# A change to a kernel

A Trainium2 kernel in raw Bass. Each change is traced through the code before it is run; then its result is given, and at the end why.

## The inputs

From the reference program:

~~~python
kernel_name = 'mk_decoder_postln_d2_seqx_r8_653d2b'
~~~

The reference program's inputs, by name, type and shape:

~~~text
x: float32 [4, 256, 256]
ctx_512: float32 [4, 256, 64]
L0_attn_q_a_w: float32 [256, 192]
L0_attn_q_a_ln_w: float32 [192]
L0_attn_q_b_w: float32 [192, 6144]
L0_attn_kv_a_w: float32 [256, 128]
L0_attn_kv_a_ln_w: float32 [64]
L0_attn_kv_b_w: float32 [64, 8192]
L0_attn_o_w: float32 [4096, 256]
L0_xattn_Wq: float32 [64, 64]
L0_xattn_Wk: float32 [64, 64]
L0_xattn_gamma_raw: float32 []
L0_ffn_Wr: float32 [256, 7]
L0_ffn_br: float32 [7]
L0_ffn_gate_bias: float32 [7]
L0_ffn_Wup: float32 [7, 256, 256]
L0_ffn_bup: float32 [7, 256]
L0_ffn_Wgate: float32 [7, 256, 256]
L0_ffn_bgate: float32 [7, 256]
L0_ffn_Wdown: float32 [7, 256, 256]
L0_ffn_bdown: float32 [7, 256]
L0_ffn_Wsu: float32 [256, 256]
L0_ffn_bsu: float32 [256]
L0_ffn_Wsg: float32 [256, 256]
L0_ffn_bsg: float32 [256]
L0_ffn_Wsd: float32 [256, 256]
L0_ffn_bsd: float32 [256]
L1_attn_Wqkv: float32 [256, 768]
L1_attn_bqkv: float32 [768]
L1_attn_Wout: float32 [256, 256]
L1_attn_bout: float32 [256]
L1_xattn_W_k: float32 [64, 64]
L1_xattn_b_k: float32 [64]
L1_xattn_ln_gamma: float32 [256]
L1_xattn_ln_beta: float32 [256]
L1_ffn_w_gate: float32 [1024, 256]
L1_ffn_w_up: float32 [1024, 256]
L1_ffn_w_down: float32 [256, 1024]
~~~

## The kernel

This version passes the check below. Parts that the changes do not touch are left out, as marked.

~~~python
from contextlib import ExitStack
import numpy as np
import concourse.bass as bass
from concourse import mybir
F32 = mybir.dt.float32
F32R = mybir.dt.float32r
U32 = mybir.dt.uint32
I32 = mybir.dt.int32
ALU = mybir.AluOpType
ACT = mybir.ActivationFunctionType
P = 128
B, S, D = 4, 256, 256
T = B * S
NT = T // P
TB = S // P
DC = D // P
HALF = 512
NHALF = T // HALF
TH = HALF // P
CTX = 64
NH, QLR, KVLR, DR, DN, DV = 32, 192, 64, 64, 128, 128
KQ = QLR // 2
DQK = DN + DR
GH = 4
NG = NH // GH
NEG = -1.0e30
TOPK = int(S * 0.3)
E_ROUTED = 7
NE = E_ROUTED + 1
H1, HD1 = 16, 16
HS1 = 32
HEADS_PER_TILE = P // HD1
G1 = H1 // GH
HID = 1024
HT = HID // P
LN_EPS = 1e-5
class Queue:
    def __init__(self, sem):
        self.sem, self.count, self.todo, self.seen = sem, 0, [], {}
    def add(self, fn, *waits, signal=True):
        need = {}
        stack = list(waits)
        while stack:
            w = stack.pop()
            if w is None:
                continue
            if isinstance(w, list):
                stack.extend(w)
                continue
            sem, value = w
            if self.seen.get(id(sem), 0) < value:
                need[id(sem)] = (sem, max(value, need.get(id(sem), (sem, 0))[1]))
        for key, (sem, value) in need.items():
            self.seen[key] = value
        self.count += signal
        self.todo.append((list(need.values()), fn, signal))
        return (self.sem, self.count) if signal else None
    def play(self, eng):
        for waits, fn, signal in self.todo:
            for sem, value in waits:
                eng.wait_ge(sem, value)
            ins = fn(eng) if fn else None
            if signal:
                ins.then_inc(self.sem, 1)
class Slot:
    def __init__(self, t):
        self.t, self.free, self.taken = t, [], False
    def __setattr__(self, name, value):
        object.__setattr__(self, name, value)
        if name == "free":
            object.__setattr__(self, "taken", False)
class Ring:
    def __init__(self, slots):
        self.slots, self.at = slots, 0
    def next(self):
        s = self.slots[self.at % len(self.slots)]
        assert not s.taken, "its last user has not said when it is free"
        s.taken = True
        self.at += 1
        return s
class Pair:
    def __init__(self, hi, lo):
        self.hi, self.lo = hi, lo
    def __getitem__(self, key):
        return Pair(self.hi[key], self.lo[key])
def plain(ap):
    return ap.bitcast(F32)
def build(nc, a, out_dram):
    with ExitStack() as ctx:
        scope = [(ctx, "left")]
        def sb(name, shape, dt=F32):
            stack, side = scope[0]
            return stack.enter_context(nc.sbuf_tensor(name, shape, dt, side=side))
        def stage_memory(side="left"):
            stack = ctx.enter_context(ExitStack())
            scope[0] = (stack, side)
            return stack
        def last_so_far():
            return [(q.sem, q.count) for q in (pe, act, dve, pool)]
        def sem(name):
            return ctx.enter_context(nc.semaphore(name))
        def ring(name, n, shape, dt=F32):
            return Ring([Slot(sb(f"{name}{i}", shape, dt)) for i in range(n)])
        def pair(name, shape):
            return Pair(sb(name + "_hi", shape, F32R), sb(name + "_lo", shape, F32R))
        def pair_ring(name, n, shape):
            return Ring([Slot(pair(f"{name}{i}", shape)) for i in range(n)])
        pe, act, dve, pool, sp = (Queue(sem(n)) for n in ("pe_done", "act_done", "dve_done", "pool_done", "sp_done"))
        banks = [Slot(ctx.enter_context(nc.psum_tensor(f"bank{i}", [P, 512], F32))) for i in range(8)]
        loads = [0]
        def load(pairs, *waits):
            done = sem(f"load{loads[0]}")
            loads[0] += 1
            for n, (dst, src) in enumerate(pairs):
                sp.add(lambda e, dst=dst, src=src: e.dma_start(dst, src).then_inc(done, 16),
                       *(waits if n == 0 else ()), signal=False)
            return (done, 16 * len(pairs))
        def mm(out, terms, *waits, start=True, stop=True, shared=False, signal=True):
            passes = []
            for lhsT, rhs in terms:
                if isinstance(lhsT, Pair):
                    passes += [(lhsT.hi, rhs.hi), (lhsT.hi, rhs.lo), (lhsT.lo, rhs.hi)]
                else:
                    passes.append((lhsT, rhs))
            for n, (lhsT, rhs) in enumerate(passes):
                first, last = n == 0, n == len(passes) - 1
                token = pe.add(
                    lambda e, lhsT=lhsT, rhs=rhs, s=start and first, z=stop and last: nc.tensor.matmul(
                        out, lhsT, rhs, start=s, stop=z, skip_group_check=shared),
                    *(waits if first else ()), signal=signal and last)
            return token
        def transpose(out, in_, *waits, signal=False):
            rows = in_.shape[0]
            return pe.add(lambda e: nc.tensor.transpose(out, in_, ident[0:rows, 0:rows]), *waits, signal=signal)
        def act_op(out, in_, func, *waits, **kw):
            return act.add(lambda e: e.activation(out, in_, func, **kw), *waits)
        def ts(q, out, in0, s1, s2, op0, op1, *waits):
            if op1 is None:
                return q.add(lambda e: e.tensor_scalar(out, in0, s1, None, op0), *waits)
            return q.add(lambda e: e.tensor_scalar(out, in0, s1, s2, op0, op1), *waits)
        def tt(q, out, in0, in1, op, *waits):
            return q.add(lambda e: e.tensor_tensor(out, in0, in1, op), *waits)
        def stt(q, out, in0, s, in1, op0, op1, *waits):
            return q.add(lambda e: e.scalar_tensor_tensor(out=out, in0=in0, scalar=s, in1=in1, op0=op0, op1=op1),
                         *waits)
        def split_psum(dst, src, *waits):
            hi = act_op(dst.hi, src, ACT.Copy, *waits)
            lo = tt(dve, dst.lo, src, plain(dst.hi), ALU.subtract, hi, *waits)
            return [hi, lo]
        def split_sbuf(dst, src, *waits):
            hi = act_op(dst.hi, src, ACT.Copy, *waits)
            lo = tt(pool, dst.lo, src, plain(dst.hi), ALU.subtract, hi, *waits)
            return [hi, lo]
        background, ready = [], {}
        def advance():
            for task in list(background):
                try:
                    next(task)
                except StopIteration:
                    background.remove(task)
        def given(key):
            return ready[key]
        def need(key):
            while key not in ready:
                assert background, key
                advance()
            return ready[key]
        def pipeline(tasks):
            running, wait = [], 0
# ... lines 170 to 175 left out
                    if period:
                        break
                wait -= 1
                for task in list(running):
                    try:
                        next(task)
                    except StopIteration:
                        running.remove(task)
                advance()
        ident = sb("identity", [P, P])
        iota = sb("iota", [P, NE])
        x = sb("x", [P, NT, D])
        y = sb("y", [P, NT, D])
        xT = sb("xT_plain", [P, DC, T])
        xT_pair = pair("xT", [P, DC, T])
        qaT = xT_pair[0:KQ, :, :]
        ctxT = sb("ctxT", [CTX, T])
        adjacency = sb("adjacency", [P, NT, D])
        kv_tok = sb("kv_tok", [P, NT, CTX])
        kvT = sb("kvT", [CTX, T])
        p_ring = ring("probs", 8, [P, 2 * S])
        pT_ring = ring("probsT", 6, [P, 2 * S])
        soft_ring = ring("soft", 14, [P, 3, 2])
        RAW, SPLIT = GH * (QLR + 2 * KVLR + D) + 2 * GH * DR, 3 * DC * D
        raw_ring = ring("w_raw", 2, [P, RAW])
        w_ring = pair_ring("w_split", 2, [P, SPLIT])
        gate_col = sb("gate_col", [P, 4])
        w_router = pair("w_router", [P, DC, NE])
        w_router_in = sb("w_router_in", [P, DC, NE])
        router_rows = sb("router_rows", [P, 2, NE])
        b_down = sb("b_down", [NE, D])
# ... lines 207 to 210 left out
        rt_stat = ring("rt_stat", 3, [P, TB, NE])
        probs_e = sb("probs_e", [P, NT, NE])
        probs_eT_ring = ring("probs_eT", 2, [NE, S])
        stat_ring = ring("stat", 5, [P, 3, 2 * NT])
        bn_ring = ring("bn", 3, [P, NT, 8])
        b_qkv = sb("b_qkv", [P, 3 * D])
        w_out1 = sb("w_out1", [P, G1, D])
# ... lines 218 to 227 left out
        memory_heads0 = stage_memory()
        key_tok = sb("key_tok", [P, NT, KVLR + DR])
        ctx_pair_ring = pair_ring("ctx_pair", 2, [P, 2, S])
        memory0 = stage_memory()
        mask0 = sb("mask0", [P, S])
        rope0 = sb("rope0", [P, TB, 2, DR])
        keyT = sb("keyT", [P, T])
        qk_x = sb("qk_x", [CTX, 2, T])
        sim_ring = ring("sim", 2, [P, 3, S])
        best_ring = ring("best", 2, [P, 8])
        w_qk_x = sb("w_qk_x", [CTX, 2, CTX])
        w_kv_x = sb("w_kv_x", [CTX, CTX])
        kv_bias_col = sb("kv_bias_col", [CTX, 1])
        kv_bias_row = sb("kv_bias_row", [P, CTX])
        memory_front = stage_memory()
        w_down0 = sb("w_down0", [P, DC, QLR + KVLR + DR])
        q_ln = sb("q_ln", [KQ, 2])
        kv_ln = sb("kv_ln", [P, KVLR])
        low = sb("low", [P, NT, QLR + KVLR + DR])
        sums = sb("sums", [P, NHALF, 2, TH])
        square = sb("square", [P, 2, QLR])
        rope_tmp = sb("rope_tmp", [P, 2, NT, DR])
        l_xT = load([(xT[:, :, :], a["xT"].rearrange("(c p) t -> p c t", p=P))])
        l_low = load([(w_down0[:, :, 0:QLR], a["L0_attn_q_a_w"].rearrange("(c p) n -> p c n", p=P)),
                      (w_down0[:, :, QLR:], a["L0_attn_kv_a_w"].rearrange("(c p) n -> p c n", p=P))])
        raw0 = {}
        def raw_views(slot):
            t = slot.t
            cuts = np.cumsum([0, GH * QLR, GH * KVLR, 2 * GH * DR, GH * KVLR, GH * D])
            nope, k_lat, rot, v_lat, o = (slice(int(m), int(n)) for m, n in zip(cuts[:-1], cuts[1:]))
            return (t[:, nope].rearrange("p (h q) -> p h q", h=GH), t[:, k_lat].rearrange("p (h d) -> p h d", h=GH),
                    t[0:KQ, rot].rearrange("p (c h d) -> p c h d", c=2, h=GH),
                    t[:, v_lat].rearrange("p (h d) -> p h d", h=GH), t[:, o].rearrange("p (h n) -> p h n", h=GH))
        def load_group_weights(g):
            slot = raw_ring.next()
            nope, k_lat, rot, v_lat, o = raw_views(slot)
            h = slice(g * GH, (g + 1) * GH)
            w_q_in = load([(nope, a["w_nopeT"][:, h, :]), (k_lat, a["w_k_latT"][:, h, :])]
                          + [(rot[:, c, :, :], a["w_rot"][c * KQ:(c + 1) * KQ, h, :]) for c in range(2)], slot.free)
            w_v_in = load([(v_lat, a["w_v_latT"][:, h, :]), (o, a["w_o"][:, h, :])])
            raw0[g] = (slot, w_q_in, w_v_in)
        l_const = load([(mask0[:, :], a["mask0"]),
                        (rope0[:, :, :, :], a["rope0"]), (q_ln[:, :], a["q_ln"]),
                        (kv_ln[:, :], a["L0_attn_kv_a_ln_w"].partition_broadcast(P))])
        load_group_weights(0)
        l_ident = load([(ident[:, :], a["identity"])])
        l_x = load([(x[:, :, :], a["x"].rearrange("b (t p) d -> p (b t) d", p=P))])
        l_ctx = load([(ctxT[:, :], a["ctxT"])])
        l_x0 = load([(w_qk_x[:, 0, :], a["L0_xattn_WqT"]), (w_qk_x[:, 1, :], a["L0_xattn_WkT"]),
                     (gate_col[:, 0:1], a["gamma_raw"].partition_broadcast(P)),
                     (w_kv_x[:, :], a["L1_xattn_WkT"]), (kv_bias_col[:, :], a["L1_b_col"]),
                     (kv_bias_row[:, :], a["L1_xattn_b_k"].partition_broadcast(P))])
        load_group_weights(1)
        RSQRT_SEED, NEWTON_STEPS = float(0x5F3759DF), 3
        def rsqrt(v, n, eps, *waits, q=None):
            slot = stat_ring.next()
            ve, r, s = (slot.t[:, i, 0:n] for i in range(3))
            w_v = ts(dve, ve, v, eps, None, ALU.add, None, slot.free, *waits)
            w = ts(dve, r.bitcast(I32), ve.bitcast(I32), 1, None, ALU.logical_shift_right, None, w_v)
            w = ts(dve, r.bitcast(I32), r.bitcast(I32), -1.0, RSQRT_SEED, ALU.mult, ALU.add, w)
            for _ in range(NEWTON_STEPS):
                if q is pool:
                    w = tt(pool, s, r, r, ALU.mult, w)
                    w = tt(pool, s, s, ve, ALU.mult, w)
                    w = ts(pool, s, s, -0.5, 1.5, ALU.mult, ALU.add, w)
                    w = tt(pool, r, r, s, ALU.mult, w)
                else:
                    w = stt(dve, s, r, -0.5, r, ALU.mult, ALU.mult, w)
                    w = tt(dve, s, s, ve, ALU.mult, w)
                    w = stt(dve, r, s, 1.5, r, ALU.add, ALU.mult, w)
            return r, w, slot
        def statistics(src, tiles, *waits, eps=LN_EPS, q=None):
            n = len(tiles)
            bn = bn_ring.next()
            w = bn.free
            for i, t in enumerate(tiles):
                w = [dve.add(lambda e, i=i, t=t: e.bn_stats(bn.t[:, i, 0:6], src(t)), w, *waits)]
            last_stats = w
            for i, t in enumerate(tiles):
                w = [dve.add(lambda e, i=i: e.bn_aggr(bn.t[:, i, 6:8], bn.t[:, i, 0:6]), last_stats)]
            r, w_r, slot = rsqrt(bn.t[:, 0:n, 7], n, eps, w, q=q)
            return src, tiles, bn, r, slot, w_r
        def normalise(stats, dst):
            src, tiles, bn, r, slot, w_r = stats
            done = []
            for i, t in enumerate(tiles):
                done.append(ts(dve, dst(t), src(t), bn.t[:, i, 6:7], r[:, i:i + 1], ALU.subtract, ALU.mult, w_r))
            slot.free = bn.free = done[-1:]
            return done
        def down_projections():
            w_qn, w_key = [None] * NT, [None] * NT
            for h in range(NHALF):
                tiles = range(h * TH, (h + 1) * TH)
                w_copy, w_sq = [], None
                for t in tiles:
                    bank = banks[t]
                    w = mm(bank.t[:, 0:320], [(xT[:, c, t * P:(t + 1) * P], w_down0[:, c, :]) for c in range(DC)],
                           l_xT, l_low, bank.free)
                    w = (act_op(low[:, t, :], bank.t[:, 0:320], ACT.Copy, w) if t % 2 == 0 else
                         dve.add(lambda e, t=t, bank=bank: e.tensor_copy(low[:, t, :], bank.t[:, 0:320]), w))
                    bank.free = [w]
                    w_copy.append(w)
                    for i, (lo_, hi_) in enumerate(((0, QLR), (QLR, QLR + KVLR))):
                        part, total = low[:, t, lo_:hi_], sums[:, h, i, t - tiles[0]:t - tiles[0] + 1]
                        w_sq = dve.add(lambda e, part=part, i=i, total=total, n=hi_ - lo_: e.tensor_tensor_reduce(
                            out=square[:, i, 0:n], in0=part, in1=part, scale=1.0 / n, scalar=0.0,
                            op0=ALU.mult, op1=ALU.add, accum_out=total), w, w_sq)
                rot = low[:, tiles[0]:tiles[0] + TH, QLR + KVLR:].rearrange("p (b t) d -> p b t d", t=TB)
                cos_part, sin_part = (rope_tmp[:, i, tiles[0]:tiles[0] + TH, :].rearrange("p (b t) d -> p b t d", t=TB)
                                      for i in range(2))
                def row(j, lo_, hi_):
                    return rope0[:, :, j, lo_:hi_].unsqueeze(1).to_broadcast([P, TH // TB, TB, hi_ - lo_])
                hd = DR // 2
                wa = tt(pool, cos_part, rot, row(0, 0, DR), ALU.mult, w_copy, l_const)
                tt(pool, sin_part[:, :, :, 0:hd], rot[:, :, :, hd:DR], row(1, 0, hd), ALU.mult)
                wb = tt(pool, sin_part[:, :, :, hd:DR], rot[:, :, :, 0:hd], row(1, hd, DR), ALU.mult)
                key_rot = key_tok[:, tiles[0]:tiles[0] + TH, KVLR:].rearrange("p (b t) d -> p b t d", t=TB)
                w_rot = tt(pool, key_rot, cos_part, sin_part, ALU.add, wa, wb)
                r, w_r, slot = rsqrt(sums[:, h, :, :].rearrange("p a t -> p (a t)"), 2 * TH, 1e-6, w_sq)
                if h == NHALF - 1:
                    yield
                for i, t in enumerate(tiles):
                    w_qn[t] = act_op(low[:, t, 0:QLR], low[:, t, 0:QLR], ACT.Copy, w_r, w_copy[i], scale=r[:, i:i + 1])
                    w_lat = stt(dve, key_tok[:, t, 0:KVLR], low[:, t, QLR:QLR + KVLR], r[:, TH + i:TH + i + 1],
                                kv_ln[:, :], ALU.mult, ALU.mult, w_r, l_const, w_copy[i])
                    w_key[t] = [w_lat, w_rot]
                slot.free = [w_qn[tiles[-1]], w_lat]
            w_qaT, w_keyT = [], []
            for h in range(NHALF):
                tiles = range(h * TH, (h + 1) * TH)
                for c in range(2):
                    bank = banks[2 * c + h]
                    for i, t in enumerate(tiles):
                        w = transpose(bank.t[0:KQ, i * P:(i + 1) * P], low[:, t, c * KQ:(c + 1) * KQ],
                                      w_qn[t], l_ident, bank.free, signal=True)
                    cols = slice(h * HALF, (h + 1) * HALF)
                    src = bank.t[0:KQ, :]
                    w_hi = act_op(qaT.hi[:, c, cols], src, ACT.Copy, w, l_const, scale=q_ln[:, c:c + 1])
                    w_lo = stt(dve, qaT.lo[:, c, cols], src, q_ln[:, c:c + 1], plain(qaT.hi[:, c, cols]),
                               ALU.mult, ALU.subtract, w_hi)
                    bank.free = [w_lo]
                    w_qaT += [w_hi, w_lo]
                bank = banks[6 + h]
                for i, t in enumerate(tiles):
                    w = transpose(bank.t[:, i * P:(i + 1) * P], key_tok[:, t, :], w_key[t], bank.free, signal=True)
                w_keyT.append(act_op(keyT[:, h * HALF:(h + 1) * HALF], bank.t[:, :], ACT.Copy, w))
                bank.free = [w_keyT[-1]]
            ready["down"] = w_qaT, w_keyT, [w for k in w_key for w in k]
            yield
        group_weights = {}
        def prepare_group_weights(g):
            slot, w_q_in, w_v_in = raw0[g]
            nope, k_lat, rot, v_lat, o = raw_views(slot)
            dst = w_ring.next()
            n_q = 2 * GH * P
            w_q = Pair(*(t[0:KQ, 0:n_q].rearrange("p (c h d) -> p c h d", c=2, h=GH) for t in (dst.t.hi, dst.t.lo)))
            w_out = Pair(*(t[:, n_q:].rearrange("p (j n) -> p j n", n=D) for t in (dst.t.hi, dst.t.lo)))
            w_rot = split_sbuf(w_q[:, :, :, KVLR:], rot, w_q_in, dst.free)
            bank = trans.next()
            out = bank.t[0:KQ, :].rearrange("p (c h d) -> p c h d", c=2, h=GH)
            for c in range(2):
                for i in range(GH):
                    w = mm(out[:, c, i, :], [(nope[:, i, c * KQ:(c + 1) * KQ], k_lat[:, i, :])], w_q_in, bank.free)
            w_abs = split_psum(w_q[:, :, :, 0:KVLR], out, w, dst.free)
            bank.free = w_abs[-1:]
            yield
            bank = trans.next()
            for i in range(GH):
                half = i % 2
                w = mm(bank.t[half * KVLR:(half + 1) * KVLR, (i // 2) * D:(i // 2 + 1) * D],
                       [(v_lat[:, i, :], o[:, i, :])], w_v_in, bank.free, shared=True)
            w_vo = split_psum(w_out[:, :, :], bank.t[:, :].rearrange("p (j n) -> p j n", n=D), w, dst.free)
            bank.free = w_vo[-1:]
            slot.free = [w] + w_rot
            group_weights[g] = (dst, w_q, w_out, w_rot + w_abs, w_vo)
            if g + 2 < NG:
                load_group_weights(g + 2)
            else:
                load_expert(g + 2 - NG)
                if g + 2 == NG:
# ... lines 408 to 412 left out
        next(down)
        w_qaT, w_keyT, w_key = ready["down"]
        front_read = w_qaT + w_keyT + w_key
        memory_front.close()
        scope[0] = (memory0, "left")
        q_tok_ring = ring("q_tok", 3, [P, GH, P])
        rope_ring = ring("rope_buf", 2, [P, 2, GH, DR])
        qT_ring = ring("qT", 3, [P, GH, S])
        for r in (q_tok_ring, rope_ring, qT_ring):
            for slot in r.slots:
                slot.free = list(front_read)
        SCALE0 = float(DQK) ** -0.5
        def exponentials(bank, w_scores, regions, scale):
            p, st = p_ring.next(), soft_ring.next()
            top, total = st.t[:, 0, :], st.t[:, 1, :]
            w_top, w_exp = [], []
            for i, (cols, mask) in enumerate(regions):
                w_top.append(dve.add(lambda e, i=i, cols=cols, mask=mask: e.tensor_tensor_reduce(
                    out=p.t[:, cols], in0=bank.t[:, cols], in1=mask, scale=-scale, scalar=3.0e38,
                    op0=ALU.add, op1=ALU.min, accum_out=top[:, i:i + 1]), w_scores, p.free, st.free))
            bank.free = w_top[-1:]
            for i, (cols, _) in enumerate(regions):
                w_exp.append(act_op(p.t[:, cols], p.t[:, cols], ACT.Exp, w_top[i], bias=top[:, i:i + 1], scale=-1.0,
                                    accum_out=total[:, i:i + 1]))
            return p, st, regions, w_exp
        def normalised(front, engines):
            p, st, regions, w_exp = front
            inv = st.t[:, 2, :]
            w_inv = dve.add(lambda e: e.reciprocal(inv, st.t[:, 1, :]), w_exp)
            done = [ts(q, p.t[:, cols], p.t[:, cols], inv[:, i:i + 1], 1.0, ALU.mult, ALU.mult, w_inv)
                    for i, ((cols, _), q) in enumerate(zip(regions, engines))]
            st.free = done
            return p, done
        y_token = {}
        def attention_group(b, g):
            tiles = [TB * b + i for i in range(TB)]
            w_slot, w_q, w_out, w_q_done, w_out_done = group_weights[g]
            qT = qT_ring.next()
            q_toks = []
            pbanks = [proj.next() for _ in tiles]
            for i, t in enumerate(tiles):
                bank = pbanks[i]
                w = w_proj = mm(bank.t[:, :],
                       [(qaT[:, c, t * P:(t + 1) * P], w_q[:, c, :, :]) for c in range(2)],
                       w_q_done, w_qaT, bank.free)
                q, rp = q_tok_ring.next(), rope_ring.next()
                view = bank.t[:, :].rearrange("p (h d) -> p h d", d=P)
                lat, rot = view[:, :, 0:KVLR], view[:, :, KVLR:]
                hd = DR // 2
                cos = rope0[:, i, 0, :].unsqueeze(1).to_broadcast([P, GH, DR])
                sin_lo = rope0[:, i, 1, 0:hd].unsqueeze(1).to_broadcast([P, GH, hd])
                sin_hi = rope0[:, i, 1, hd:DR].unsqueeze(1).to_broadcast([P, GH, hd])
                w1 = tt(dve, rp.t[:, 0, :, :], rot, cos, ALU.mult, w, rp.free)
                tt(dve, rp.t[:, 1, :, 0:hd], rot[:, :, hd:DR], sin_lo, ALU.mult)
                w2 = tt(dve, rp.t[:, 1, :, hd:DR], rot[:, :, 0:hd], sin_hi, ALU.mult)
                w_rot = tt(pool, q.t[:, :, KVLR:], rp.t[:, 0, :, :], rp.t[:, 1, :, :], ALU.add, w1, w2, q.free)
                rp.free = [w_rot]
                w_lat = act_op(q.t[:, :, 0:KVLR], lat, ACT.Copy, w, w2, q.free)
                bank.free = [w_lat]
                q_toks.append((q, w_lat, w_rot))
            if g == NG - 1:
                xT_free[b] = [w_proj]
            to_expert = g + 2 - NG if b == B - 1 and g + 2 >= NG else None
            if to_expert is not None:
                for i in range(2):
                    split_expert(to_expert, i, w_proj)
            yield
            w_qT = []
            for i, (q, w_lat, w_rot) in enumerate(q_toks):
                bank = pbanks[i]
                for h in range(GH):
                    w = transpose(bank.t[:, h * P:(h + 1) * P], q.t[:, h, :], w_lat, w_rot, bank.free,
                                  signal=h == GH - 1)
                q.free = [w]
                w_qT.append(act_op(qT.t[:, :, i * P:(i + 1) * P], bank.t[:, :].rearrange("p (h s) -> p h s", s=P),
                                   ACT.Copy, w, qT.free))
                bank.free = [w_qT[-1]]
            yield
            fronts, probs = [], []
            keys = keyT[:, b * S:(b + 1) * S]
            for h in range(GH):
                bank = score.next()
                mm(bank.t[:, 0:S], [(qT.t[:, h, P:S], keys)], w_qT, w_keyT, bank.free, signal=False)
                w = mm(bank.t[:, S:S + P], [(qT.t[:, h, 0:P], keys[:, 0:P])])
                fronts.append(exponentials(bank, w, [(slice(0, S), mask0[:, :]), (slice(S, S + P), mask0[:, P:S])],
                                           SCALE0))
                if h == 1:
                    yield
            qT.free = [w]
            probs += [normalised(f, (pool, dve) if g == NG - 1 else (pool, pool)) for f in fronts[:2]]
            yield
            probs += [normalised(f, (pool, dve) if g == NG - 1 else (pool, pool)) for f in fronts[2:]]
            pTs = []
            for h, (p, w_p) in enumerate(probs):
                bank, pT = trans.next(), pT_ring.next()
                transpose(bank.t[:, 0:P], p.t[:, S:S + P], w_p, bank.free)
                transpose(bank.t[:, P:2 * P], p.t[:, 0:P])
                w = transpose(bank.t[:, 2 * P:3 * P], p.t[:, P:S], signal=True)
                p.free = [w]
                if h != 1:
                    w = act_op(pT.t[:, 0:3 * P], bank.t[:, 0:3 * P], ACT.Copy, w, pT.free)
                else:
                    w = dve.add(lambda e, pT=pT, bank=bank: e.tensor_copy(pT.t[:, 0:3 * P], bank.t[:, 0:3 * P]),
                                w, pT.free)
# ... lines 517 to 521 left out
            bank = pv_bank
            for h, (pT, w_pT) in enumerate(pTs):
                out = bank.t[(h % 2) * KVLR:(h % 2 + 1) * KVLR, (h // 2) * S:(h // 2 + 1) * S]
                mm(out, [(key_tok[:, tiles[0], 0:KVLR], pT.t[:, 0:S])], w_pT, w_key, bank.free,
                   stop=False, shared=True, signal=False)
                w = mm(out[:, P:S], [(key_tok[:, tiles[1], 0:KVLR], pT.t[:, S:S + P])], start=False, shared=True)
# ... lines 528 to 630 left out
        xT_free = [[] for _ in range(B)]
        def transpose_x(b, w_x, dst=None):
            bank = trans.next()
            for c in range(DC):
# ... lines 635 to 645 left out
        def x_tile(t):
            return x[:, t, :]
        def y_tile(t):
            return y[:, t, :]
# ... lines 650 to 670 left out
        def expert_views(t):
            return t[:, 0:3 * DC * D].rearrange("p (i c n) -> p i c n", i=3, c=DC)
        def load_expert(e):
            slot = raw_ring.next()
            view = expert_views(slot.t)
            names = (("L0_ffn_Wsu", "L0_ffn_Wsg", "L0_ffn_Wsd") if e == E_ROUTED else
                     ("L0_ffn_Wup", "L0_ffn_Wgate", "L0_ffn_Wdown"))
            srcs = [a[n] if e == E_ROUTED else a[n][e, :, :] for n in names]
            w_e_loaded[e] = (slot, load([(view[:, i, :, :], s.rearrange("(c p) n -> p c n", p=P))
                                         for i, s in enumerate(srcs)], slot.free))
# ... lines 681 to 695 left out
        def matrix_read(e, i, h, w):
            if h == NHALF - 1 and e + 2 < NE:
                split_expert(e + 2, i, w)
# ... lines 699 to 848 left out
        def load_qkv():
            slot = raw_ring.next()
            raw = slot.t[:, 0:3 * DC * D].rearrange("p (c n) -> p c n", c=DC)
            ready["qkv_in"] = (slot, raw, load([(raw, a["L1_attn_Wqkv"].rearrange("(c p) n -> p c n", p=P))],
                                               slot.free))
        def split_qkv():
            slot, raw, wl = ready["qkv_in"]
            dst = w_ring.next()
            w_qkv = Pair(*(t[:, :].rearrange("p (c n) -> p c n", c=DC) for t in (dst.t.hi, dst.t.lo)))
            got = split_sbuf(w_qkv[:, :, :], raw, wl, dst.free)
            slot.free = got
            ready["w_qkv"] = (dst, w_qkv, got)
            load_ffn(1)
        def load_attn1():
            z = pool.add(lambda e: e.memset(w_out1[:, :, :], 0.0))
            src = a["L1_attn_Wout"].rearrange("(g j r) n -> j r g n", j=GH, r=HD1)
            return load([(b_qkv[:, :], a["L1_attn_bqkv"].partition_broadcast(P)),
                         (b_out1[:, :], a["L1_attn_bout"].partition_broadcast(P)),
                         (mask1[:, :, :], a["mask1"]), (rope1[:, :, :, :], a["rope1"]),
                         (row_mask[:, :], a["row_mask"]),
                         (ln_rows[:, 0, :], a["L1_xattn_ln_gamma"].partition_broadcast(P)),
                         (ln_rows[:, 1, :], a["L1_xattn_ln_beta"].partition_broadcast(P))]
                        + [(w_out1[j * HS1:j * HS1 + HD1, :, :], src[j]) for j in range(GH)], z)
        qkv_ready = {}
        def project_qkv(b):
# ... lines 874 to 879 left out
            for i, t in enumerate(tiles):
# ... lines 881 to 888 left out
                hd = HD1 // 2
                def row(j, lo_, hi_):
                    return rope1[:, i, j, lo_:hi_].unsqueeze(1).to_broadcast([P, 2 * H1, hi_ - lo_])
                tt(dve, r1[:, :, 0:hd], qk[:, :, hd:HD1], row(1, 0, hd), ALU.mult, w_b, sin_part.free)
# ... lines 893 to 1019 left out
            def s_tile(t):
                return s.t[:, t - tiles[0], :]
# ... lines 1022 to 1048 left out
        MT = 2
        def ffn_views(t):
            n = 2 * DC * MT * P
            return (t[:, 0:n].rearrange("p (i c n) -> p i c n", i=2, c=DC),
                    t[:, n:n + MT * D].rearrange("p (m n) -> p m n", n=D))
        def load_ffn(u):
            slot = raw_ring.next()
            gu, dn = ffn_views(slot.t)
            m = u % (HT // MT) * MT
            cols = slice(m * P, (m + MT) * P)
            ffn_raw[u] = (slot, load([(gu[:, i, :, :], a[name].rearrange("(c p) n -> p c n", p=P)[:, :, cols])
                                      for i, name in enumerate(("w_gateT", "w_upT"))]
                                     + [(dn, a["w_downT"].rearrange("(m p) n -> p m n", p=P)[:, m:m + MT, :])],
                                     slot.free))
        NU = NHALF * HT // MT
# ... lines 1064 to 1122 left out
        def finish_ffn(h, w_y):
            stats = statistics(y_tile, range(h * TH, (h + 1) * TH), w_y, q=pool if h == 0 else None)
            yield
            store(h, normalise(stats, x_tile))
            yield
        stores = []
        def store(h, w_x):
            for i in range(2):
                done, b = sem(f"store{2 * h + i}"), 2 * h + i
                sp.add(lambda e, b=b, done=done: e.dma_start(
                    out_dram[b].rearrange("(t p) d -> p t d", p=P),
                    x[:, TB * b:TB * b + TB, :]).then_inc(done, 16), w_x[TB * (i + 1) - 1], signal=False)
                stores.append((done, 16))
        w_attn1_const = load_attn1()
# ... lines 1137 to 1152 left out
        def give(made, *waits):
            for r, filled in made:
                r.slots = filled.slots
                for slot in r.slots:
                    slot.free = list(waits)
        def experts_memory():
            assert "adjacency_done" in ready
            memory0.close()
            memory_experts.append(stage_memory("right"))
            give([(u_pair, pair_ring("u_pair", 2, [P, DC, HALF])), (g_pair, pair_ring("g_pair", 2, [P, DC, HALF]))],
                 *last_so_far())
            yield
        def heads1_memory():
            memory_heads0.close()
            stage_memory()
            read = last_so_far()
            give([(v_ring, ring("v_tok", 2, [P, TB, H1, HS1])), (q1_ring, ring("qT1", 2, [P, H1 // HEADS_PER_TILE, S])),
                  (k1_ring, ring("kT1", 2, [P, H1 // HEADS_PER_TILE, S])),
                  (q1m_ring, ring("q_masked", 2, [P, GH, S]))], *read)
            zeroed.extend(pool.add(lambda e, v=v: e.memset(v.t[...], 0.0), v.free) for v in v_ring.slots)
            yield
        def layer1_memory():
            memory_experts[0].close()
            stage_memory("right")
            give([(ctx1_ring, ring("ctx1", 2, [P, S])), (bi_ring, ring("bilinear", 2, [P, TB, S])),
                  (bi_stat, ring("bi_stat", 2, [P, 3, TB])), (outT_ring, ring("outT", 2, [CTX, S])),
                  (g1_pair, pair_ring("g1_pair", 2, [P, HALF]))], *last_so_far())
            yield
        def by_halves(e):
            return [(e, 0), (e + 1, 0), (e, 1), (e + 1, 1)]
# ... lines 1183 to 1202 left out
        for w in stores:
            sp.add(None, w, signal=False)
        block = ctx.enter_context(nc.Block())
        @block.sync
        def _(e):
            sp.play(e)
        @block.tensor
        def _(e):
            pe.play(e)
        @block.scalar
        def _(e):
            act.play(e)
        @block.vector
        def _(e):
            dve.play(e)
        @block.gpsimd
        def _(e):
            pool.play(e)
def rope_table(n, dim):
    inv = (1.0 / np.float32(10000.0) ** (np.arange(0, dim, 2, dtype=np.float32) / np.float32(dim))).astype(np.float32)
    angle = np.arange(n, dtype=np.float32)[:, None] * inv
    cos, sin = np.cos(angle).astype(np.float32), np.sin(angle).astype(np.float32)
    return np.stack([np.concatenate([cos, cos], 1), np.concatenate([-sin, sin], 1)], 1)
def constants():
    q, k = np.arange(P)[:, None], np.arange(S)[None, :]
    mask0 = np.where(k - P > q, np.float32(NEG), np.float32(0))
    rows = np.arange(S).reshape(TB, P).T
    mask1 = np.where(np.arange(S)[None, None, :] > rows[:, :, None], np.float32(-10000.0 * HD1 ** 0.5), np.float32(0))
    def by_tile(t):
        return np.ascontiguousarray(t.reshape(TB, P, *t.shape[1:]).swapaxes(0, 1))
    return {
        "identity": np.eye(P, dtype=np.float32),
        "mask0": mask0.astype(np.float32),
        "mask1": mask1.astype(np.float32),
        "rope0": by_tile(rope_table(S, DR)),
        "rope1": by_tile(rope_table(S, HD1)),
        "row_mask": (np.arange(P)[:, None] // HD1 == np.arange(HEADS_PER_TILE)[None, :]).astype(np.float32),
        "iota": np.broadcast_to(np.arange(NE, dtype=np.float32), (P, NE)).copy(),
    }
def layouts(w):
    q_b = w["L0_attn_q_b_w"].reshape(QLR, NH, DQK)
    kv_b = w["L0_attn_kv_b_w"].reshape(KVLR, NH, DN + DV)
    out = {
        "x": w["x"],
        "xT": w["x"].reshape(T, D).T,
        "ctxT": w["ctx_512"].reshape(T, CTX).T,
        "w_nopeT": q_b[:, :, :DN].transpose(2, 1, 0),
        "w_rot": q_b[:, :, DN:],
        "w_k_latT": kv_b[:, :, :DN].transpose(2, 1, 0),
        "w_v_latT": kv_b[:, :, DN:].transpose(2, 1, 0),
        "w_o": w["L0_attn_o_w"].reshape(NH, DV, D).transpose(1, 0, 2),
        "q_ln": w["L0_attn_q_a_ln_w"].reshape(2, KQ).T,
        "L0_xattn_WqT": w["L0_xattn_Wq"].T,
        "L0_xattn_WkT": w["L0_xattn_Wk"].T,
        "gamma_raw": w["L0_xattn_gamma_raw"].reshape(1),
        "L1_xattn_WkT": w["L1_xattn_W_k"].T,
        "L1_b_col": w["L1_xattn_b_k"].reshape(CTX, 1),
        "bsd_row": w["L0_ffn_bsd"].reshape(1, D),
        "bup_cols": w["L0_ffn_bup"].reshape(E_ROUTED, DC, P).transpose(2, 0, 1),
        "bsu_cols": w["L0_ffn_bsu"].reshape(DC, P).T,
        "bgate_cols": w["L0_ffn_bgate"].reshape(E_ROUTED, DC, P).transpose(2, 0, 1),
        "bsg_cols": w["L0_ffn_bsg"].reshape(DC, P).T,
        "w_gateT": w["L1_ffn_w_gate"].T,
        "w_upT": w["L1_ffn_w_up"].T,
        "w_downT": w["L1_ffn_w_down"].T,
    }
    for name in ("L0_attn_q_a_w", "L0_attn_kv_a_w", "L0_attn_kv_a_ln_w", "L0_ffn_Wr", "L0_ffn_br", "L0_ffn_gate_bias",
                 "L0_ffn_Wup", "L0_ffn_Wgate", "L0_ffn_Wdown", "L0_ffn_bdown", "L0_ffn_Wsu", "L0_ffn_Wsg", "L0_ffn_Wsd",
                 "L1_attn_Wqkv", "L1_attn_bqkv", "L1_attn_Wout", "L1_attn_bout", "L1_xattn_b_k", "L1_xattn_ln_gamma",
# ... lines 1272 to 1274 left out
def kernel(**inputs):
    from concourse import bacc
    from concourse.bass_utils import run_bass_kernel_spmd
    arrays = layouts({k: np.asarray(v) for k, v in inputs.items()})
    arrays.update(constants())
    arrays = {k: np.ascontiguousarray(v) for k, v in arrays.items()}
    nc = bacc.Bacc("TRN2", target_bir_lowering=False, num_devices=1)
    aps = {k: nc.dram_tensor("in_" + k, v.shape, mybir.dt.from_np(v.dtype), kind="ExternalInput").ap()
           for k, v in arrays.items()}
    out = nc.dram_tensor("out", (B, S, D), F32, kind="ExternalOutput").ap()
# ... lines 1285 to 1288 left out
~~~

## The check

Each version is built for the chip and then run in the instruction-level simulator with its race detector on. The run must end, and the outputs must be finite and agree with the reference within bounds. A version can fail by a data race, a semaphore race, a deadlock, NaN or inf, wrong values, a read of memory that it has not written, or a refusal by the build. The simulator fills memory that was never written with NaN and refuses most reads of bytes that still belong to an earlier tile.

## Change 1, to the kernel above

~~~diff
--- before.py
+++ after.py
@@ -19,7 +19,7 @@
 TH = HALF // P
 CTX = 64
 NH, QLR, KVLR, DR, DN, DV = 32, 192, 64, 64, 128, 128
-KQ = QLR // 2
+QREST = QLR - P
 DQK = DN + DR
 GH = 4
 NG = NH // GH
@@ -151,6 +151,12 @@
             hi = act_op(dst.hi, src, ACT.Copy, *waits)
             lo = tt(pool, dst.lo, src, plain(dst.hi), ALU.subtract, hi, *waits)
             return [hi, lo]
+        def split_query_weights(q, dst, src, *waits):
+            hi = act_op(dst.hi, src, ACT.Copy, *waits)
+            lo = tt(q, dst.lo[:, 0, :, :], src[:, 0, :, :], plain(dst.hi[:, 0, :, :]), ALU.subtract, hi, *waits)
+            twice = dst.hi[QREST:, 1, :, :]
+            rest = tt(dve, twice, src[QREST:, 1, :, :], plain(twice), ALU.subtract, hi, *waits)
+            return [hi, lo, rest]
         background, ready = [], {}
         def advance():
             for task in list(background):
@@ -188,7 +194,7 @@
         y = sb("y", [P, NT, D])
         xT = sb("xT_plain", [P, DC, T])
         xT_pair = pair("xT", [P, DC, T])
-        qaT = xT_pair[0:KQ, :, :]
+        qaT = xT_pair
         ctxT = sb("ctxT", [CTX, T])
         adjacency = sb("adjacency", [P, NT, D])
         kv_tok = sb("kv_tok", [P, NT, CTX])
@@ -240,30 +246,32 @@
         kv_bias_col = sb("kv_bias_col", [CTX, 1])
         kv_bias_row = sb("kv_bias_row", [P, CTX])
         memory_front = stage_memory()
-        w_down0 = sb("w_down0", [P, DC, QLR + KVLR + DR])
-        q_ln = sb("q_ln", [KQ, 2])
+        Q0 = KVLR + DR
+        w_down0 = sb("w_down0", [P, DC, KVLR + DR + QLR])
+        q_ln = sb("q_ln", [P, 2])
         kv_ln = sb("kv_ln", [P, KVLR])
-        low = sb("low", [P, NT, QLR + KVLR + DR])
+        low = sb("low", [P, NT, Q0 + QLR + QREST])
         sums = sb("sums", [P, NHALF, 2, TH])
         square = sb("square", [P, 2, QLR])
         rope_tmp = sb("rope_tmp", [P, 2, NT, DR])
         l_xT = load([(xT[:, :, :], a["xT"].rearrange("(c p) t -> p c t", p=P))])
-        l_low = load([(w_down0[:, :, 0:QLR], a["L0_attn_q_a_w"].rearrange("(c p) n -> p c n", p=P)),
-                      (w_down0[:, :, QLR:], a["L0_attn_kv_a_w"].rearrange("(c p) n -> p c n", p=P))])
+        l_low = load([(w_down0[:, :, Q0:], a["L0_attn_q_a_w"].rearrange("(c p) n -> p c n", p=P)),
+                      (w_down0[:, :, 0:Q0], a["L0_attn_kv_a_w"].rearrange("(c p) n -> p c n", p=P))])
         raw0 = {}
         def raw_views(slot):
             t = slot.t
             cuts = np.cumsum([0, GH * QLR, GH * KVLR, 2 * GH * DR, GH * KVLR, GH * D])
             nope, k_lat, rot, v_lat, o = (slice(int(m), int(n)) for m, n in zip(cuts[:-1], cuts[1:]))
             return (t[:, nope].rearrange("p (h q) -> p h q", h=GH), t[:, k_lat].rearrange("p (h d) -> p h d", h=GH),
-                    t[0:KQ, rot].rearrange("p (c h d) -> p c h d", c=2, h=GH),
+                    t[:, rot].rearrange("p (c h d) -> p c h d", c=2, h=GH),
                     t[:, v_lat].rearrange("p (h d) -> p h d", h=GH), t[:, o].rearrange("p (h n) -> p h n", h=GH))
         def load_group_weights(g):
             slot = raw_ring.next()
             nope, k_lat, rot, v_lat, o = raw_views(slot)
             h = slice(g * GH, (g + 1) * GH)
             w_q_in = load([(nope, a["w_nopeT"][:, h, :]), (k_lat, a["w_k_latT"][:, h, :])]
-                          + [(rot[:, c, :, :], a["w_rot"][c * KQ:(c + 1) * KQ, h, :]) for c in range(2)], slot.free)
+                          + [(rot[:, 0, :, :], a["w_rot"][0:P, h, :])]
+                          + [(rot[at:at + QREST, 1, :, :], a["w_rot"][P:QLR, h, :]) for at in (0, QREST)], slot.free)
             w_v_in = load([(v_lat, a["w_v_latT"][:, h, :]), (o, a["w_o"][:, h, :])])
             raw0[g] = (slot, w_q_in, w_v_in)
         l_const = load([(mask0[:, :], a["mask0"]),
@@ -321,18 +329,19 @@
                 w_copy, w_sq = [], None
                 for t in tiles:
                     bank = banks[t]
-                    w = mm(bank.t[:, 0:320], [(xT[:, c, t * P:(t + 1) * P], w_down0[:, c, :]) for c in range(DC)],
+                    w = mm(bank.t[:, 0:Q0 + QLR], [(xT[:, c, t * P:(t + 1) * P], w_down0[:, c, :]) for c in range(DC)],
                            l_xT, l_low, bank.free)
-                    w = (act_op(low[:, t, :], bank.t[:, 0:320], ACT.Copy, w) if t % 2 == 0 else
-                         dve.add(lambda e, t=t, bank=bank: e.tensor_copy(low[:, t, :], bank.t[:, 0:320]), w))
+                    w = (act_op(low[:, t, 0:Q0 + QLR], bank.t[:, 0:Q0 + QLR], ACT.Copy, w) if t % 2 == 0 else
+                         dve.add(lambda e, t=t, bank=bank: e.tensor_copy(low[:, t, 0:Q0 + QLR],
+                                                                         bank.t[:, 0:Q0 + QLR]), w))
                     bank.free = [w]
                     w_copy.append(w)
-                    for i, (lo_, hi_) in enumerate(((0, QLR), (QLR, QLR + KVLR))):
+                    for i, (lo_, hi_) in enumerate(((Q0, Q0 + QLR), (0, KVLR))):
                         part, total = low[:, t, lo_:hi_], sums[:, h, i, t - tiles[0]:t - tiles[0] + 1]
                         w_sq = dve.add(lambda e, part=part, i=i, total=total, n=hi_ - lo_: e.tensor_tensor_reduce(
                             out=square[:, i, 0:n], in0=part, in1=part, scale=1.0 / n, scalar=0.0,
                             op0=ALU.mult, op1=ALU.add, accum_out=total), w, w_sq)
-                rot = low[:, tiles[0]:tiles[0] + TH, QLR + KVLR:].rearrange("p (b t) d -> p b t d", t=TB)
+                rot = low[:, tiles[0]:tiles[0] + TH, KVLR:Q0].rearrange("p (b t) d -> p b t d", t=TB)
                 cos_part, sin_part = (rope_tmp[:, i, tiles[0]:tiles[0] + TH, :].rearrange("p (b t) d -> p b t d", t=TB)
                                       for i in range(2))
                 def row(j, lo_, hi_):
@@ -347,24 +356,26 @@
                 if h == NHALF - 1:
                     yield
                 for i, t in enumerate(tiles):
-                    w_qn[t] = act_op(low[:, t, 0:QLR], low[:, t, 0:QLR], ACT.Copy, w_r, w_copy[i], scale=r[:, i:i + 1])
-                    w_lat = stt(dve, key_tok[:, t, 0:KVLR], low[:, t, QLR:QLR + KVLR], r[:, TH + i:TH + i + 1],
+                    q, twice = low[:, t, Q0:Q0 + QLR], low[:, t, Q0 + QLR:]
+                    w_twice = ts(pool, twice, q[:, P:], r[:, i:i + 1], 1.0, ALU.mult, ALU.mult, w_r, w_copy[i])
+                    w_qn[t] = [act_op(q, q, ACT.Copy, w_r, w_copy[i], w_twice, scale=r[:, i:i + 1]), w_twice]
+                    w_lat = stt(dve, key_tok[:, t, 0:KVLR], low[:, t, 0:KVLR], r[:, TH + i:TH + i + 1],
                                 kv_ln[:, :], ALU.mult, ALU.mult, w_r, l_const, w_copy[i])
                     w_key[t] = [w_lat, w_rot]
-                slot.free = [w_qn[tiles[-1]], w_lat]
+                slot.free = w_qn[tiles[-1]] + [w_lat]
             w_qaT, w_keyT = [], []
             for h in range(NHALF):
                 tiles = range(h * TH, (h + 1) * TH)
                 for c in range(2):
                     bank = banks[2 * c + h]
                     for i, t in enumerate(tiles):
-                        w = transpose(bank.t[0:KQ, i * P:(i + 1) * P], low[:, t, c * KQ:(c + 1) * KQ],
+                        w = transpose(bank.t[:, i * P:(i + 1) * P], low[:, t, Q0 + c * P:Q0 + (c + 1) * P],
                                       w_qn[t], l_ident, bank.free, signal=True)
                     cols = slice(h * HALF, (h + 1) * HALF)
-                    src = bank.t[0:KQ, :]
-                    w_hi = act_op(qaT.hi[:, c, cols], src, ACT.Copy, w, l_const, scale=q_ln[:, c:c + 1])
-                    w_lo = stt(dve, qaT.lo[:, c, cols], src, q_ln[:, c:c + 1], plain(qaT.hi[:, c, cols]),
-                               ALU.mult, ALU.subtract, w_hi)
+                    w_hi = act_op(qaT.hi[:, c, cols], bank.t[:, :], ACT.Copy, w, l_const, scale=q_ln[:, c:c + 1])
+                    n = (P, QREST)[c]
+                    w_lo = stt(dve, qaT.lo[0:n, c, cols], bank.t[0:n, :], q_ln[0:n, c:c + 1],
+                               plain(qaT.hi[0:n, c, cols]), ALU.mult, ALU.subtract, w_hi)
                     bank.free = [w_lo]
                     w_qaT += [w_hi, w_lo]
                 bank = banks[6 + h]
@@ -380,15 +391,16 @@
             nope, k_lat, rot, v_lat, o = raw_views(slot)
             dst = w_ring.next()
             n_q = 2 * GH * P
-            w_q = Pair(*(t[0:KQ, 0:n_q].rearrange("p (c h d) -> p c h d", c=2, h=GH) for t in (dst.t.hi, dst.t.lo)))
+            w_q = Pair(*(t[:, 0:n_q].rearrange("p (c h d) -> p c h d", c=2, h=GH) for t in (dst.t.hi, dst.t.lo)))
             w_out = Pair(*(t[:, n_q:].rearrange("p (j n) -> p j n", n=D) for t in (dst.t.hi, dst.t.lo)))
-            w_rot = split_sbuf(w_q[:, :, :, KVLR:], rot, w_q_in, dst.free)
+            w_rot = split_query_weights(pool, w_q[:, :, :, KVLR:], rot, w_q_in, dst.free)
             bank = trans.next()
-            out = bank.t[0:KQ, :].rearrange("p (c h d) -> p c h d", c=2, h=GH)
-            for c in range(2):
-                for i in range(GH):
-                    w = mm(out[:, c, i, :], [(nope[:, i, c * KQ:(c + 1) * KQ], k_lat[:, i, :])], w_q_in, bank.free)
-            w_abs = split_psum(w_q[:, :, :, 0:KVLR], out, w, dst.free)
+            out = bank.t[:, :].rearrange("p (c h d) -> p c h d", c=2, h=GH)
+            for i in range(GH):
+                mm(out[:, 0, i, :], [(nope[:, i, 0:P], k_lat[:, i, :])], w_q_in, bank.free, signal=False)
+                for at in (0, QREST):
+                    w = mm(out[at:at + QREST, 1, i, :], [(nope[:, i, P:], k_lat[:, i, :])], shared=True)
+            w_abs = split_query_weights(dve, w_q[:, :, :, 0:KVLR], out, w, dst.free)
             bank.free = w_abs[-1:]
             yield
             bank = trans.next()
@@ -452,9 +464,10 @@
             pbanks = [proj.next() for _ in tiles]
             for i, t in enumerate(tiles):
                 bank = pbanks[i]
-                w = w_proj = mm(bank.t[:, :],
-                       [(qaT[:, c, t * P:(t + 1) * P], w_q[:, c, :, :]) for c in range(2)],
-                       w_q_done, w_qaT, bank.free)
+                cols = slice(t * P, (t + 1) * P)
+                w = w_proj = mm(bank.t[:, :], [(qaT[:, 0, cols], w_q[:, 0, :, :]), (qaT.hi[:, 1, cols], w_q.hi[:, 1, :, :]),
+                                               (qaT.lo[0:QREST, 1, cols], w_q.hi[0:QREST, 1, :, :])],
+                                w_q_done, w_qaT, bank.free)
                 q, rp = q_tok_ring.next(), rope_ring.next()
                 view = bank.t[:, :].rearrange("p (h d) -> p h d", d=P)
                 lat, rot = view[:, :, 0:KVLR], view[:, :, KVLR:]
@@ -1251,7 +1264,7 @@
         "w_k_latT": kv_b[:, :, :DN].transpose(2, 1, 0),
         "w_v_latT": kv_b[:, :, DN:].transpose(2, 1, 0),
         "w_o": w["L0_attn_o_w"].reshape(NH, DV, D).transpose(1, 0, 2),
-        "q_ln": w["L0_attn_q_a_ln_w"].reshape(2, KQ).T,
+        "q_ln": np.stack([w["L0_attn_q_a_ln_w"][0:P], np.tile(w["L0_attn_q_a_ln_w"][P:QLR], 2)], 1),
         "L0_xattn_WqT": w["L0_xattn_Wq"].T,
         "L0_xattn_WkT": w["L0_xattn_Wk"].T,
         "gamma_raw": w["L0_xattn_gamma_raw"].reshape(1),
~~~

### Trace

1. The diff in order.
   - `KQ` becomes `QREST` = 64.
   - `split_query_weights` is added: one ACT op and two subtractions.
   - `qaT` covers all 128 partitions.
   - `w_down0` and `low` put the kv columns first; `low` grows to 384 columns. `q_ln` is [P, 2].
   - `rot` is loaded by three DMAs instead of two.
   - `down_projections` moves its column ranges, adds a Pool product `twice`, transposes 128 columns and narrows `qaT.lo` for c=1.
   - `prepare_group_weights` uses 128 partitions and writes chunk 1 twice, at partitions 0 and 64.
   - The projection takes five passes.
   - `layouts` rebuilds `q_ln`.

2. Name `KQ`. Its printed uses were `qaT`, `q_ln`, `raw_views`, the `rot` load, the transposes and the `src` read from their banks, `w_q`, `out`, `nope` and `layouts`; each is replaced. Lines left out cannot be checked. `Q0` = 64+64 = 128 is set before its uses.

3. Algebra. Is any product lost or doubled? Chunk 0 is a `Pair`, so it gives hi·hi, hi·lo, lo·hi over latents 0..127. For chunk 1, `w_q.hi` rows 0..63 hold W_hi; rows 64..127 hold `src - hi` = W_lo, written over `twice`. `qaT.hi[:, 1]` holds q_hi on both halves, so the K=128 pass gives q_hi·W_hi + q_hi·W_lo. The last pass adds q_lo·W_hi with K=64. Nothing is missing. Both operands of that pass start at partition 0 with 64 rows.

4. Space. Front: `w_down0` 2·320·4 = 2560, `q_ln` 8, `kv_ln` 256, `low` 8·384·4 = 12288, `sums` 64, `square` 1536, `rope_tmp` 4096, total 20808 bytes. After `memory_front.close()` the same place takes `q_tok` 6144, `rope_buf` 4096 and `qT` 12288, total 22528. The old peak there was already higher than the new front, so the front cannot be what overflows.

5. Column ranges. `w_down0[:, :, 0:Q0]` takes the 128 kv columns, `[Q0:]` the 192 query ones. The product fills bank columns 0..319, copied to `low[..., 0:320]`. Squares: i=0 reads 128..319 (n=192), i=1 reads 0..63 (n=64), so `r[:, i]` stays the query factor and `r[:, TH+i]` the kv one. Rope reads 64..127, the former last 64 of kv_a. The key latents read 0..63. All agree.

6. Pool's `twice`. `w_twice` reads `q[:, P:]` = low columns 256..319 and writes 320..383, after `w_r` and `w_copy[i]`. Can ACT's in-place scaling overwrite 256..319 first, giving a double scale? The ACT op lists `w_twice` among its waits, so it cannot. Could DVE still be squaring that tile? `w_r` follows `w_sq` on the DVE queue, with the wait in `rsqrt`. The op has a [P,1] SBUF scalar and SBUF operands, legal for GpSimd.

7. Release of `r`. Pool now reads the stat slot. For tile 3 `slot.free` = `[act, w_twice, w_lat]`; `w_qn[...]` is a list, so the concatenation is valid Python. Pool, ACT and DVE readers are each covered, earlier tiles by lower counts. `transpose` receives a list and `Queue.add` flattens it.

8. Transposes. c=0 reads low 128..255; c=1 reads 256..383, that is q[128:192] then its copy. Each writes [128,128]; four fill banks 0..3 completely. ACT writes all 128 rows of `qaT.hi`. `q_ln` column 1 is the 64 tail weights tiled twice, giving a (128, 2) array. `w_lo` for c=1 uses rows 0..63 in every operand. `qaT.lo[64:, 1]` stays unwritten; does the projection read it? Its only chunk 1 lo operand is `qaT.lo[0:QREST, 1, cols]`. Closed.

9. Does front memory reuse see the new Pool access? `front_read` contains `w_hi`, which waits for the final transpose, which follows `w_qn[t]` with `w_twice`. The chain reaches every new read and write of `low`.

10. Raw load. `rot[:, 0]` gets latents 0..127; `rot[0:64, 1]` and `rot[64:128, 1]` each get 128..191, shapes [64,4,64] on both sides. Five pairs give a wait of 80 on the load's own semaphore, matching `16 * len(pairs)`. SP meets `slot.free` at the first DMA before issuing the rest. For g=2 that free list is the last v/o matmul plus all three `w_rot` tokens, so Pool's and the new DVE's reads of raw are both included.

11. `split_query_weights` for rope weights. ACT writes `hi` for both chunks; Pool writes `lo[:, 0]` after `hi`; DVE rewrites `hi[64:, 1]` after `hi`. Do Pool and DVE overlap? Pool reads chunk 0 of hi and writes lo; DVE touches chunk 1 of hi only. The in-place DVE op has output and input at identical addresses, element for element. Both SBUF inputs start at partition 64, one quadrant, so the cross-quadrant hang does not apply. `w_q.lo[:, 1]` is never written; step 3's passes never read it.

12. Absorbed weights. For i=0: an M=128 matmul to columns 0..63, then two M=64 matmuls to columns 256..319 at partitions 0 and 64; for i=3 columns 192..255 and 448..511. All 512 columns on 128 partitions are written. Every matmul has start and stop both set, so could a later start damage an earlier result? The Trainium skill's PSUM page says `first_mm` clears bits, not data, and nothing accumulates afterwards. The unsignalled one precedes signalled ones on PE, and MATMULs complete in program order, so `w` covers all twelve. `w_q_in` and `bank.free` are waited on by the first.

13. PSUM readers. ACT copies the bank; `lo` and `rest` on DVE wait for `hi`, so two engines never read the bank together. `bank.free = w_abs[-1:]` is `rest`, later than `lo` on the same DVE queue and after `hi`. Each DVE op has one PSUM input and one SBUF input, and `out[64:]` matches `twice` at partition 64.

14. Projection. `w_q_done` = six tokens, both `rest` tokens included, so PE cannot read the half-made `twice` region. Passes: start on the first, stop on the fifth, one group in the bank. Operands are F32R, each written through an F32R output, the overwritten half too. `w_proj` follows all five, so `xT_free` and `split_expert(..., w_proj)` remain sound; the callees are partly left out.

15. Deadlock. DVE now waits for ACT's rope-weight copy, which waits for loads. Every wait names a token already added when the instruction is queued, so the order of generation satisfies all queues. No cycle follows.

16. Weighing. No printed line yields a fault. The riskiest new access is DVE's in-place rewrite of `dst.hi[QREST:, 1]` between ACT's write and PE's read; it is closed by `hi` in its waits and by `return [hi, lo, rest]` entering `w_q_done`. Remaining doubt lies in unseen lines and builder checks. The forecast is a pass.

Verdict before the run: it passes the check (chance of passing: 90 in 100).

### Result

The version passed the check.

## Why change 1 passed

A near version failed with a data race:

~~~text
RaceCondition: Serialization hazard (Pool instruction with Q7 core 4 reading SBUF partitions 64-79 then Pool instruction with Q7 core 0 reading SBUF partitions 64-79): the earlier instruction is Pool instruction #18 and engine Pool is only synchronized with Pool instructions through #16 when the current instruction issues; two Q7 cores both reading, or both writing, the same 16 SBUF partitions at the same time can corrupt data and hang the Pool engine (seen on trn2 hardware). Make the Pool engine wait for the earlier instruction's completion before it issues the current one.
Earlier instruction:
[cut]
~~~

From that version to this one:

~~~diff
--- before.py
+++ after.py
@@ -152,9 +152,10 @@
             lo = tt(pool, dst.lo, src, plain(dst.hi), ALU.subtract, hi, *waits)
             return [hi, lo]
-        def split_stacked(q, dst, src, *waits):
-            n = dst.shape[0] // 2
-            hi = act_op(dst, src, ACT.Copy, *waits)
-            lo = tt(q, dst[n:], src[n:], plain(dst[n:]), ALU.subtract, hi, *waits)
-            return [hi, lo]
+        def split_query_weights(q, dst, src, *waits):
+            hi = act_op(dst.hi, src, ACT.Copy, *waits)
+            lo = tt(q, dst.lo[:, 0, :, :], src[:, 0, :, :], plain(dst.hi[:, 0, :, :]), ALU.subtract, hi, *waits)
+            twice = dst.hi[QREST:, 1, :, :]
+            rest = tt(dve, twice, src[QREST:, 1, :, :], plain(twice), ALU.subtract, hi, *waits)
+            return [hi, lo, rest]
         background, ready = [], {}
         def advance():
@@ -393,6 +394,5 @@
             w_q = Pair(*(t[:, 0:n_q].rearrange("p (c h d) -> p c h d", c=2, h=GH) for t in (dst.t.hi, dst.t.lo)))
             w_out = Pair(*(t[:, n_q:].rearrange("p (j n) -> p j n", n=D) for t in (dst.t.hi, dst.t.lo)))
-            w_rot = split_sbuf(w_q[:, 0, :, KVLR:], rot[:, 0, :, :], w_q_in, dst.free)
-            w_rot += split_stacked(pool, w_q.hi[:, 1, :, KVLR:], rot[:, 1, :, :], w_q_in, dst.free)
+            w_rot = split_query_weights(pool, w_q[:, :, :, KVLR:], rot, w_q_in, dst.free)
             bank = trans.next()
             out = bank.t[:, :].rearrange("p (c h d) -> p c h d", c=2, h=GH)
@@ -401,6 +401,5 @@
                 for at in (0, QREST):
                     w = mm(out[at:at + QREST, 1, i, :], [(nope[:, i, P:], k_lat[:, i, :])], shared=True)
-            w_abs = split_psum(w_q[:, 0, :, 0:KVLR], out[:, 0, :, :], w, dst.free)
-            w_abs += split_stacked(dve, w_q.hi[:, 1, :, 0:KVLR], out[:, 1, :, :], w, dst.free)
+            w_abs = split_query_weights(dve, w_q[:, :, :, 0:KVLR], out, w, dst.free)
             bank.free = w_abs[-1:]
             yield
~~~

The easiest place to break was the second subtraction for the rope weights. It works on partitions 64 to 127 only, next to a Pool subtraction over all 128. The line that keeps it right is `rest = tt(dve, twice, src[QREST:, 1, :, :], plain(twice), ALU.subtract, hi, *waits)`, which sends it to DVE. Pool keeps only `lo`, whose operands start at partition 0.

The near version called `split_stacked(pool, w_q.hi[:, 1, :, KVLR:], ...)`, whose subtraction reads `src[n:]` and `dst[n:]` from partition 64. Q7 cores are counted from the operand's start (settled fact). Core 4 reads partitions 64-79 for an operand starting at 0, and core 0 reads them for one starting at 64. Its waits named `hi` and the loads, not the preceding Pool instruction. The message fits this: core 4, then core 0, with Pool synchronized only through #16 while #18 was outstanding. The later instruction is the stacked subtraction, the only Pool instruction that the repair takes off Pool; the earlier one is likely `split_sbuf`'s `lo`. The message gives the rule for overlapping reads; the Trainium skill's GPSIMD page adds that consecutive Pool instructions are no barrier between cores.

The DVE rewrite is ordered too: it waits for `hi`, and `return [hi, lo, rest]` puts it into `w_q_done` before PE reads.

On a chip. No chip run of this version is shown, and a pass in the simulator leaves that open.

The trace in hindsight. The forecast was right. Steps 11 and 14 decided it: the rewrite waits for ACT's `hi`, and PE waits for six tokens. Recounted and holding: 20808 and 22528 bytes, the load value 80, twelve matmuls, five passes. Step 11 placed Pool on chunk 0 and DVE on the upper half but, between the two, asked only about shared bytes; the Q7 mapping from the start partition, on which the near version failed, was never tested. Step 6 likewise checked Pool operand legality, not core overlap. The pass settles, for the simulator, the doubts of step 2 about leftover `KQ` uses, of step 14 about the partly unseen `split_expert`, and of step 16 about unseen lines and builder checks.

To carry over. When a change splits work at partition 64, list each Pool instruction's start partition and check whether a differently based neighbour makes two Q7 cores read, or write, the same 16 partitions without a wait on the earlier instruction's completion. Disjoint bytes do not close that question.
